# A change to a kernel

A Trainium2 kernel in raw Bass. Each change is traced through the code before it is run; then its result is given, and at the end why.

## The kernel

This version passes the check below. Parts that the changes do not touch are left out, as marked.

~~~python
from contextlib import ExitStack
import concourse.bass as bass
from concourse import mybir
F32 = mybir.dt.float32
F16 = mybir.dt.float16
BF16 = mybir.dt.bfloat16
I32 = mybir.dt.int32
ALU = mybir.AluOpType
ACT = mybir.ActivationFunctionType
AX = mybir.AxisListType
B, T, D = 32, 256, 128
P = 128
TT = T // P
NT = B * TT
H, DH = 16, 8
HG = 4
# ... lines 17 to 41 left out
def program(nc, a, out):
    ctx = ExitStack()
    with ctx:
# ... lines 45 to 50 left out
        x_sb = sb("x_sb", [P, NT, D])
        hTr = sb("hT", [P, NT * RW])
        hT = hTr[:, 0:NT * P]
# ... lines 54 to 74 left out
        logit = [sb("logit0", [P, NT, E0]), sb("logit1", [P, NT, E1])]
        blank = shared[:, 2 * NJ * T:2 * NJ * T + 4 * RW].rearrange("p (n c) -> p n c", c=RW)
        comb3 = [sb("comb3_0", [P, NT, 3, E0], BF16)]
# ... lines 78 to 83 left out
        toki = sb("toki", [P, NT], I32)
# ... lines 85 to 87 left out
        slot = sb("slot", [P, NT, 2], I32)
# ... lines 89 to 106 left out
        zdp = sb("zdp", [P, NT, 1])
# ... lines 108 to 111 left out
        identb = sb("identb", [P, P], BF16)
        ones = sb("ones", [P, 1])
        spare = sb("spare", [P, CH])
        maskQ = sb("maskQ", [P, P], BF16)
# ... lines 116 to 124 left out
        stats = sb("stats", [P, NT, 6])
        mean = sb("mean", [P, NT])
        rstd = sb("rstd", [P, NT])
        away = sb("away", [P, NT])
        dev = sb("dev", [P, NT])
        var = sb("var", [P, NT])
# ... lines 131 to 134 left out
        rt = sb("rt", [P, NT, E0])
        rank = sb("rank", [P, NT, E0])
        rt1 = rt[:].rearrange("p n e -> p (n e)")[:, 0:QN * E1].rearrange("p (n e) -> p n e", e=E1)
        rank1 = rank[:].rearrange("p n e -> p (n e)")[:, 0:QN * E1].rearrange("p (n e) -> p n e", e=E1)
        rm = sb("rm", [P, NT, 1])
        kt = sb("kt", [P, NT, 1])
# ... lines 141 to 154 left out
        mx = sb("mx", [P, TT, NJ, HG])
# ... lines 156 to 183 left out
        OP = pb("OP", [P, 2, 512])
        M = pb("M", [P, 2, 512])
        bank = [SP[0][:, 0, :], SP[0][:, 1, :], SP[1][:, 0, :], SP[1][:, 1, :],
                OP[:, 0, :], OP[:, 1, :], M[:, 0, :], M[:, 1, :]]
        g_dram = [nc.dram_tensor(f"g_dram{n}", (B, D), F32, kind="Internal").ap() for n in range(4)]
        gate_dram = nc.dram_tensor("gate_dram", (HG, B, NJ), F32, kind="Internal").ap()
# ... lines 190 to 196 left out
        row_out, row_in, gate_out, gate_in = sem("row_out"), sem("row_in"), sem("gate_out"), sem("gate_in")
# ... lines 198 to 202 left out
        def sems(kind, n, names):
            return {k: sem(f"{kind}{n}_{k}") for k in names.split()}
        norm_s = [sems("norm", 0, "stat z zT h x gelu"),
                  sems("norm", 1, "gelu rexp wload0 wload1 whi wlo")]
        att_s = [sems("att", 0, "proj qkv sq guess rn scaled hi lo turned0 turned1 turned2 vs score exp pv o aT wo wr x var stat z zT h low lg xin"),
                 sems("att", 1, "init stat z2 z2T ha proj raw hi lo vs turned0 turned1 turned2 again0 again1 again2 mfill mred mrow score exp sel pv o aT wo wr x "
# ... lines 209 to 225 left out
        CHUNKS = 4
        CHOSEN = [b1_ + 5 for _, b1_ in PARTS_B]
        def part_of(n):
            q = [b0 <= n < b1_ for b0, b1_ in PARTS_B].index(True)
            return q, n - PARTS_B[q][0]
        def sent_rows(q):
            return 16 * 2 * TT * sum(b1_ - b0 for b0, b1_ in PARTS_B[q % 2:q + 1:2])
        def z3_at(n):
# ... lines 234 to 240 stand in the diff
                return (shared[:] if c < 2 else ksT[:].rearrange("p a j t -> p (a j t)").bitcast(F32))[:, at:at + COLS[0] // 2]
            return free[:, (c % 2) * COLS[l] // 2:(c % 2 + 1) * COLS[l] // 2]
        def weight_part(l, c, part):
            return w16[l][:, c // 2, part, (c % 2) * COLS[l] // 2:(c % 2 + 1) * COLS[l] // 2]
        @block.sync
        def _(sp):
            def weights(l):
                s = norm_s[1]
                for c in range(CHUNKS):
                    if l and c >= 2:
                        sp.wait_ge(s["wlo"], CHUNKS * l + c - 1)
                    sp.dma_start(stage(l, c), a[f"w{c // 2 + 1}_{l}"][:, (c % 2) * COLS[l] // 2:(c % 2 + 1) * COLS[l] // 2]
# ... lines 253 to 258 left out
            for i in range(8):
                sp.dma_start(x_sb[:, i * 8:i * 8 + 8, :], xd[:, i * 8:i * 8 + 8, :]).then_inc(x_in[i], 16)
# ... lines 261 to 264 left out
            def spread(n):
                sp.wait_ge(row_out, 64)
                sp.dma_start(rows[:].rearrange("p b d -> p (b d)"),
                             g_dram[n].rearrange("b d -> (b d)").partition_broadcast(P)).then_inc(row_in, 16)
            spread(0)
            sp.wait_ge(gl_fin, 1)
            sp.dma_start(gate_dram.rearrange("g b j -> b g j"), gs[:].rearrange("b (g j) -> b g j", g=HG)).then_inc(gate_out, 16)
            sp.wait_ge(gate_out, 16)
            for g in range(HG):
                sp.dma_start(gateG[32 * g:32 * g + 32].rearrange("p b j -> p (b j)"),
                             gate_dram[g].rearrange("b j -> (b j)").partition_broadcast(32)).then_inc(gate_in, 16)
# ... lines 276 to 290 left out
            for e in range(E1):
                n = HROWS // BLK // E1
                sp.dma_start(hd[:, n * e:n * e + n, :], blank.rearrange("p n c -> p (n c)").unsqueeze(1).to_broadcast([P, n, 4 * RW])
# ... lines 294 to 306 left out
            def turn_again(b):
                for part, pieces in enumerate((((0, 0, NJ), (1, 0, NJ // 2)), ((1, NJ // 2, NJ),))):
# ... lines 309 to 311 left out
                    for t, j0, j1 in pieces:
                        sp.dma_start(qs3[b % 3][:, j0:j1, t * P:(t + 1) * P],
                                     st2[b % 2][:, 0, t * H + HG * j0:t * H + HG * j1].rearrange("p h f d -> p (h f d)"),
# ... lines 315 to 342 left out
            for c in range(NT // 4):
# ... lines 344 to 347 left out
                if c >= 3:
                    sp.wait_ge(k["done"], c - 2)
                    sp.dma_start(od[:, 4 * (c - 3):4 * (c - 2), :], x_sb[:, 4 * (c - 3):4 * (c - 2), :]).then_inc(y_out, 16)
            for c in range(NT // 4 - 3, NT // 4):
                sp.wait_ge(k["done"], c + 1)
                sp.dma_start(od[:, 4 * c:4 * c + 4, :], x_sb[:, 4 * c:4 * c + 4, :]).then_inc(y_out, 16)
            sp.wait_ge(y_out, 16 * NT // 4)
            phase(sp, 5)
        @block.gpsimd
        def _(pool):
            one_s = ones[:, 0:1].to_broadcast([P, T])
            def weight_low(c):
                s = norm_s[1]
                pool.wait_ge(s["whi"], c + 1)
                pool.tensor_tensor(weight_part(0, c, 1), stage(0, c), weight_part(0, c, 0),
                                   ALU.subtract).then_inc(s["wlo"], 1)
            pool.memset(ident[:], 0.0)
            pool.memset(maskQ[:], 0.0)
# ... lines 366 to 369 left out
            pool.affine_select(out=maskQ[:], in_=maskQ[:], compare_op=ALU.is_ge, fill=NEG,
# ... lines 371 to 373 left out
            pool.tensor_copy(identb[:], ident[:])
# ... lines 375 to 382 left out
            pool.iota(toki[:], pattern=[[1, NT]], base=0, channel_multiplier=NT)
# ... lines 384 to 405 left out
            def causal():
# ... lines 407 to 417 left out
                def low(b):
                    pool.wait_ge(s["hi"], b + 1)
                    heads = qkv[:, 0:2].rearrange("p w t (h d) -> p w (t h) d", d=DH)
                    pool.tensor_tensor(st2[b % 2][:, 0, :, 1, :], heads[:, 0], st2[b % 2][:, 0, :, 0, :], ALU.subtract)
                    pool.tensor_tensor(st2[b % 2][:, 1, :, 2, :], heads[:, 1], st2[b % 2][:, 1, :, 0, :],
                                       ALU.subtract).then_inc(s["lo"], 1)
                def place_v(b):
                    if b >= 3:
                        pool.wait_ge(s["pv"], CH * (b - 2))
                    pool.tensor_tensor(vs3[b % 3][:, :, :, 0:DH].rearrange("p t h d -> p (t h) d"),
                                       qkv[:, 2].rearrange("p t (h d) -> p (t h) d", d=DH),
                                       one_s[:, 0:T].rearrange("p (n d) -> p n d", d=DH), ALU.mult).then_inc(s["vs"], 1)
# ... lines 430 to 436 left out
                for b in range(2):
                    low(b)
                    place_v(b)
                q = n = 0
                for b in range(B):
                    for u in range(CH):
                        select(b, u)
                        if u == 1 and b + 2 < B:
                            low(b + 2)
                            place_v(b + 2)
# ... lines 447 to 456 left out
            def spread_y():
# ... lines 458 to 464 left out
                for c in range(NT // 4):
                    pool.wait_ge(k[f"yin{c % 4}"], 32 * (c // 4 + 1))
                    pool.tensor_tensor(yb[:, c % 4, 0], yb[:, c % 4, 0], yb[:, c % 4, 1], ALU.add).then_inc(k["sum"], 1)
            def dense():
# ... lines 469 to 482 left out
                def lengths(b):
                    pool.wait_ge(s["guess"], b + 1)
                    newton(rn[:, b % 2], n2[:, b % 2], nt[:]).then_inc(s["rn"], 1)
                def place_v(b):
                    pool.wait_ge(s["qkv"], b + 1)
                    if b >= 3:
                        pool.wait_ge(s["pv"], CH * (b - 2))
                    pool.tensor_tensor(vsd[b % 3][:, :, :, 0:DH].rearrange("p t h d -> p (t h) d"),
                                       qkvd[b % 2][:, 2].rearrange("p t (h d) -> p (t h) d", d=DH),
                                       one_s[:, 0:T].rearrange("p (n d) -> p n d", d=DH), ALU.mult).then_inc(s["vs"], 1)
                def deviation(c):
                    at = slice(2 * TT * c, 2 * TT * c + 2 * TT)
                    pool.wait_ge(s["var"], c + 1)
                    newton(rstd[:, at], var[:, at], dev[:, at])
                    pool.drain()
                    pool.tensor_tensor(away[:, at], mean[:, at], rstd[:, at], ALU.mult).then_inc(s["stat"], 1)
# ... lines 499 to 507 stand in the diff
                        deviation((b - 3) // 2)
                    if b + 2 < B:
                        place_v(b + 2)
                    if b >= 4:
# ... lines 512 to 519 stand in the diff
                    low(n)
            def experts(l, E):
                s = exp_s[l]
                def one(g, par):
                    for e in range(1, E):
# ... lines 525 to 541 left out
        def _(act):
# ... lines 543 to 548 left out
            def weight_high(l, c):
                s = norm_s[1]
                act.wait_ge(s[f"wload{c % 2}"], 32 + (16 * (c // 2 + 1) if l else 0))
                act.activation(weight_part(l, c, 0), stage(l, c), ACT.Copy, scale=WSCALE)
                act.drain()
                act.activation(stage(l, c), stage(l, c), ACT.Copy, scale=WSCALE).then_inc(s["whi"], 1)
            def norm(b):
                s = norm_s[0]
                act.wait_ge(s["zT"], b + 1)
                act.activation(hT[:, b * T:(b + 1) * T], bank[b % 2][:, 0:T], ACT.Identity,
                               bias=modT[0][:, SA, b:b + 1], scale=modT[0][:, CA, b:b + 1]).then_inc(s["h"], 1)
            def gate(b):
                s = norm_s[0]
                act.wait_ge(s["x"], b + 1)
# ... lines 563 to 580 stand in the diff
                    act.wait_ge(s["qkv"], b + 1)
                    if b:
                        act.wait_ge(s["guess"], b)
                    act.activation(sq[:], qkvd[b % 2][:, 0:2], ACT.Square).then_inc(s["sq"], 1)
                def high(b):
                    act.wait_ge(s["scaled"], b + 1)
                    if b >= 2:
                        act.wait_ge(s[f"turned{(b - 2) % 3}"], 64 * ((b - 2) // 3 + 1))
                    heads = qkvd[b % 2][:, 0:2].rearrange("p w t (h d) -> p w (t h) d", d=DH)
                    wide = [P, TT * H, 2, DH]
                    act.activation(std[b % 2][:, 0, :, 0:3:2, :], heads[:, 0].unsqueeze(2).to_broadcast(wide), ACT.Copy)
                    act.activation(std[b % 2][:, 1, :, 0:2, :], heads[:, 1].unsqueeze(2).to_broadcast(wide),
                                   ACT.Copy).then_inc(s["hi"], 1)
# ... lines 594 to 599 left out
                def normal(n):
                    act.wait_ge(s["stat"], n // 2 + 1)
                    if n:
                        act.wait_ge(s["zT"], n)
                    for t in range(TT):
                        k = TT * n + t
                        last = act.activation(z[:, 0, t, :], x_sb[:, k, :], ACT.Identity, bias=away[:, k:k + 1],
                                              scale=rstd[:, k:k + 1])
                    last.then_inc(s["z"], 1)
                def enter(n):
                    act.wait_ge(s["zT"], n + 1)
                    if n >= 2:
                        act.wait_ge(s["lg"], n - 1)
                        act.wait_ge(s["low"], n - 1)
                    for dst in (h16[:, 0, n], hcur[:, n % 2, :]):
# ... lines 615 to 630 stand in the diff
                    exp(b, 2)
                    if b + 2 < B:
                        high(b + 2)
                    exp(b, 3)
                    exp(b, 4)
                    if b + 3 < B:
                        square(b + 3)
                    if b >= 3:
                        normal(b - 3)
                    exp(b, 5)
                    exp(b, 6)
# ... lines 642 to 647 stand in the diff
            def router():
                s = norm_s[1]
                act.wait_ge(s["rexp"], 1)
                act.activation(rt[:], rt[:], ACT.Exp).then_inc(s["gelu"], 1)
            def causal():
                s, r = att_s[1], rt_s
                def scaled(dst, tile):
                    return act.activation(dst, x_sb[:, tile, :], ACT.Identity, bias=away[:, tile:tile + 1],
                                          scale=rstd[:, tile:tile + 1])
# ... lines 657 to 676 left out
                def high(b):
                    act.drain()
                    if b >= 2:
                        act.wait_ge(s[f"again{(b - 2) % 3}"], 48 * ((b - 2) // 3 + 1))
                    heads = qkv[:, 0:2].rearrange("p w t (h d) -> p w (t h) d", d=DH)
                    wide = [P, TT * H, 2, DH]
                    act.activation(st2[b % 2][:, 0, :, 0:3:2, :], heads[:, 0].unsqueeze(2).to_broadcast(wide), ACT.Copy)
                    act.activation(st2[b % 2][:, 1, :, 0:2, :], heads[:, 1].unsqueeze(2).to_broadcast(wide),
                                   ACT.Copy).then_inc(s["hi"], 1)
# ... lines 686 to 716 left out
                act.wait_ge(s["stat"], 1)
# ... lines 718 to 721 left out
                for b in range(2):
                    raw(b)
                    high(b)
                z2(2)
                enter(2)
                for b in range(B):
                    exp(b, 0)
                    if b + 2 < B:
                        raw(b + 2)
                        high(b + 2)
                    if b - 1 in CHOSEN:
                        route_exp(CHOSEN.index(b - 1))
# ... lines 734 to 749 left out
                for n in range(B - 5, B + 1):
# ... lines 751 to 756 left out
                    if B - 4 <= n < B:
                        weight_high(1, n - (B - 4))
# ... lines 759 to 814 left out
        def _(dve):
            def first_stats(chunks):
                for i in chunks:
                    dve.wait_ge(x_in[i], 16)
                    for k in range(8):
                        dve.bn_stats(stats[:, 8 * i + k, :], x_sb[:, 8 * i + k, :])
# ... lines 821 to 825 left out
            def rsqrt(y, x, t):
                guess(y, x)
                for _ in range(3):
# ... lines 829 to 835 left out
            def statistics(at=slice(0, NT)):
                m, d, v, raw = mean[:, at], dev[:, at], var[:, at], stats[:, at, :]
                dve.tensor_tensor(m, raw[:, :, 1], raw[:, :, 4], ALU.add)
                dve.tensor_tensor(d, raw[:, :, 1], raw[:, :, 4], ALU.subtract)
                dve.tensor_tensor(v, raw[:, :, 2], raw[:, :, 5], ALU.add)
                dve.drain()
                dve.tensor_scalar(m, m, 0.5, None, ALU.mult)
                dve.tensor_tensor(d, d, d, ALU.mult)
                dve.tensor_scalar(v, v, 1.0 / D, LN_EPS, ALU.mult, ALU.add)
                dve.drain()
                dve.scalar_tensor_tensor(v, d, 0.25, v, ALU.mult, ALU.add)
                dve.drain()
                rsqrt(rstd[:, at], v, d)
            def tile_stats(k, tiles):
                for t in range(tiles):
                    dve.bn_stats(stats[:, k + t, :], x_sb[:, k + t, :])
# ... lines 852 to 869 left out
            def gains():
                dve.wait_ge(g_mm, 1)
                for l in range(2):
                    dve.tensor_copy(graw[:, 2 * l:2 * l + 2, :].rearrange("p n d -> p (n d)"), bank[4 + l][0:B, 2 * D:4 * D])
                dve.drain()
                flat = [v.rearrange("p n d -> p (n d)") for v in (graw, gsign, gmag)]
                dve.tensor_scalar(flat[1], flat[0], 0.0, 2.0, ALU.is_ge, ALU.mult)
                dve.scalar_tensor_tensor(flat[2], flat[0], -1.0, flat[0], ALU.mult, ALU.max)
                dve.drain()
                dve.tensor_scalar(flat[2], flat[2], 0.25, None, ALU.max)
                dve.drain()
                dve.scalar_tensor_tensor(flat[0], flat[1], -1.0, flat[2], ALU.add, ALU.mult).then_inc(g_fin, 1)
            def blanks():
                dve.wait_ge(rt_s["blank"], 1)
                dve.tensor_copy(bidf[:], bidx[:])
                dve.memset(blank[:, :, D:D + 1], float(B * T))
                dve.memset(blank[:, :, D + 3:D + 4], -1.0)
                for g in range(NBLK):
                    dve.tensor_scalar(offg[:, g, :], offi[:], float(g * BLK), None, ALU.add)
                dve.memset(seen[:], 0.0)
                dve.drain().then_inc(rt_s["blank"], 1)
            def bias_rows():
                dve.wait_ge(w_in, 16 * len(LOADS))
                b2w = oT[0:2].rearrange("p j t -> p (j t)")
                dve.tensor_scalar(b2w, b2w, WSCALE, None, ALU.mult)
                dve.drain()
# ... lines 896 to 910 stand in the diff
                dve.wait_ge(gl_exp, 1)
                dve.tensor_scalar(gl[:], gl[:], 1.0, None, ALU.add)
                dve.drain()
                dve.scalar_tensor_tensor(gs[:], gs[:], 1.0, gl[:], ALU.add, ALU.mult)
# ... lines 915 to 929 stand in the diff
                s = att_s[0]
                def take(b):
                    if b >= 2:
                        dve.wait_ge(s["vs"], b - 1)
                    for t in range(TT):
                        dve.wait_ge(s["proj"], TT * b + t + 1)
                        last = dve.tensor_tensor(qkvd[b % 2][:, :, t, :], M[:, t, 0:3 * D].rearrange("p (w d) -> p w d", w=3),
                                                 bqkv[:].rearrange("p (w d) -> p w d", w=3), ALU.add)
                    last.then_inc(s["qkv"], 1)
                def lengths(b):
                    x, y = n2[:, b % 2], rn[:, b % 2]
                    dve.wait_ge(s["sq"], b + 1)
                    dve.tensor_reduce(x.unsqueeze(2), sq[:].rearrange("p w t (h d) -> p (w t h) d", d=DH), AX.X, ALU.add)
                    dve.drain()
                    dve.tensor_scalar(x, x, NORM_EPS ** 2, None, ALU.max)
                    dve.drain()
                    guess(y, x).then_inc(s["guess"], 1)
                def unit(b):
                    heads = qkvd[b % 2][:, 0:2].rearrange("p w t (h d) -> p (w t h) d", d=DH)
                    dve.wait_ge(s["rn"], b + 1)
                    dve.tensor_tensor(heads, heads, rn[:, b % 2].unsqueeze(2).to_broadcast([P, 2 * TT * H, DH]),
                                      ALU.mult).then_inc(s["scaled"], 1)
                def low(b):
                    dve.wait_ge(s["hi"], b + 1)
                    heads = qkvd[b % 2][:, 0:2].rearrange("p w t (h d) -> p w (t h) d", d=DH)
                    wide = [P, TT * H, 2, DH]
                    for w, dst in enumerate((std[b % 2][:, 0, :, 1:4:2, :], std[b % 2][:, 1, :, 2:4, :])):
                        last = dve.tensor_tensor(dst, heads[:, w].unsqueeze(2).to_broadcast(wide),
                                                 std[b % 2][:, w, :, 0:1, :].to_broadcast(wide), ALU.subtract)
                    last.then_inc(s["lo"], 1)
                def tail_t(b, i):
                    dve.wait_ge(s["pv"], CH * b + 4 * i + 4)
                    dve.transpose(oT[:, 2 * i:2 * i + 2, :].rearrange("p j t -> p (j t)"), OP[:, i, :]).then_inc(s["o"], 1)
                def tail_n(b):
# ... lines 964 to 966 left out
                    dve.tensor_tensor(r4, r4, gateG[:, b, :].unsqueeze(2).unsqueeze(3).to_broadcast([P, NJ, T // 32, 1]), ALU.mult)
                    dve.drain()
                    dve.tensor_tensor(an[:].rearrange("p (s j) d -> p j s d", j=NJ), o4[:, :, :, 0:DH],
                                      r4.to_broadcast([P, NJ, T // 32, DH]), ALU.mult)
                    dve.drain()
                    dve.transpose(aT[:], an[:].rearrange("p n d -> p (n d)")).then_inc(s["aT"], 1)
                def tail_w(b):
                    dve.wait_ge(s["wo"], b + 1)
                    w = OP[:, 1, T:T + TT * D].rearrange("p (t d) -> p t d", t=TT)
                    dve.tensor_tensor(ao[:], w, bo[:].unsqueeze(1).to_broadcast([P, TT, D]), ALU.add).then_inc(s["wr"], 1)
                def tail_g(b):
                    dve.drain()
                    dve.tensor_tensor(ao[:], ao[:], rows[:, b:b + 1, :].to_broadcast([P, TT, D]), ALU.mult)
                def tail_x(b):
                    dve.drain()
                    xs = x_sb[:, TT * b:TT * b + TT, :]
                    dve.tensor_tensor(xs, xs, ao[:], ALU.add).then_inc(s["x"], 1)
                def variance(c):
                    at = slice(2 * TT * c, 2 * TT * c + 2 * TT)
# ... lines 986 to 991 left out
                    dve.tensor_scalar(mean[:, at], mv[:, :, 0], -1.0, None, ALU.mult)
                    dve.drain()
                    guess(rstd[:, at], v).then_inc(s["var"], 1)
                def extra(n):
                    nx, par = NX[1], n % 2
                    dve.wait_ge(s["lg"], n + 1)
                    dve.tensor_tensor(xt[:, par], M[:, 1, 0:TT * nx].rearrange("p (t x) -> p t x", t=TT),
                                      bx[1][:].unsqueeze(1).to_broadcast([P, TT, nx]), ALU.add).then_inc(s["xin"], 1)
                def depth(n):
                    nx, par = NX[1], n % 2
                    dve.drain()
                    dve.tensor_copy(logit[0][:, TT * n:TT * n + TT, :], xt[:, par, :, 0:E0])
# ... lines 1004 to 1029 stand in the diff
                    if b + 2 < B:
                        unit(b + 2)
                    if b + 3 < B:
                        take(b + 3)
                    if b:
                        tail_w(b - 1)
                    if b + 2 < B:
                        low(b + 2)
                    if b:
                        tail_g(b - 1)
                    if b + 3 < B:
                        lengths(b + 3)
# ... lines 1042 to 1057 left out
                tile_stats(NT - TT, TT)
# ... lines 1059 to 1062 left out
            def causal():
                s, r = att_s[1], rt_s
                dve.drain()
                statistics()
                dve.scalar_tensor_tensor(away[:], mean[:], -1.0, rstd[:], ALU.mult, ALU.mult)
                dve.drain().then_inc(s["stat"], 1)
# ... lines 1069 to 1074 left out
                def max_row(b, part):
                    at = (slice(0, 3 * H // 2), slice(3 * H // 2, 2 * H))[part]
                    dve.drain()
                    dve.wait_ge(s[f"turned{b % 3}"], 64 * (b // 3 + 1))
                    dve.tensor_scalar(st2[b % 2][:, 0, at, 3, 0:1], mx[:].rearrange("p t j g -> p (t j g)")[:, at].unsqueeze(2),
                                      -1.0 / MSHIFT, None, ALU.mult).then_inc(s["mrow"], 1)
                def tail_t(b, i):
                    dve.wait_ge(s["pv"], CH * b + 4 * i + 4)
                    dve.transpose(oT[:, 2 * i:2 * i + 2, :].rearrange("p j t -> p (j t)"), OP[:, i, :]).then_inc(s["o"], 1)
# ... lines 1084 to 1087 left out
                def tail_n(b, j):
                    dve.tensor_tensor(an[:].rearrange("p (s j) d -> p j s d", j=NJ)[:, 2 * j:2 * j + 2],
                                      o4[:, 2 * j:2 * j + 2, :, 0:DH],
                                      r4[:, 2 * j:2 * j + 2].to_broadcast([P, 2, T // 32, DH]), ALU.mult)
# ... lines 1092 to 1094 left out
                def tail_w(b):
                    dve.wait_ge(s["wo"], b + 1)
                    w = OP[:, 1, T:T + TT * D].rearrange("p (t d) -> p t d", t=TT)
                    dve.tensor_tensor(ao[:], w, rows[:, b:b + 1, :].to_broadcast([P, TT, D]), ALU.mult).then_inc(s["wr"], 1)
                def tail_x(b):
                    dve.drain()
                    xs = x_sb[:, TT * b:TT * b + TT, :]
# ... lines 1102 to 1105 left out
                def stats3(c):
                    at = slice(8 * c, 8 * c + 8)
                    dve.drain()
                    dve.wait_ge(s["z2"], 4 * c + 4)
                    statistics(at)
                    dve.scalar_tensor_tensor(away[:, at], mean[:, at], -1.0, rstd[:, at], ALU.mult, ALU.mult)
                    dve.drain().then_inc(s["stat3"], 1)
                def low3(n):
# ... lines 1114 to 1116 left out
                    dve.tensor_tensor(hh[:, n % 2, 1, :], hcur[:, n % 2, :], hh[:, n % 2, 0, :],
                                      ALU.subtract).then_inc(s["lo3"], 1)
                def logits(n):
                    dve.wait_ge(s["lg"], n + 1)
                    dve.tensor_tensor(logit[1][:, TT * n:TT * n + TT, :],
                                      M[:, 0, 0:TT * E1].rearrange("p (t x) -> p t x", t=TT),
                                      bx[3][:].unsqueeze(1).to_broadcast([P, TT, E1]), ALU.add).then_inc(s["xin"], 1)
                dve.wait_ge(row_in, 48)
# ... lines 1125 to 1128 left out
                for b in range(B):
# ... lines 1130 to 1150 left out
                    if b - 1 in CHOSEN:
                        ranks(CHOSEN.index(b - 1))
# ... lines 1153 to 1157 left out
                    if b in CHOSEN:
                        choose(CHOSEN.index(b))
                    if b - 1 in CHOSEN:
                        place(CHOSEN.index(b - 1))
# ... lines 1162 to 1172 left out
                for n in range(B - 5, B):
# ... lines 1174 to 1177 left out
                    else:
                        weight_low(n - (B - 4))
# ... lines 1180 to 1186 left out
            def weight_low(c):
                s = norm_s[1]
                dve.wait_ge(s["whi"], CHUNKS + c + 1)
                dve.tensor_tensor(weight_part(1, c, 1), stage(1, c), weight_part(1, c, 0), ALU.subtract).then_inc(s["wlo"], 1)
            def choose(q):
# ... lines 1192 to 1196 left out
                order = desc[:].unsqueeze(1).to_broadcast(wide)
                src = L
                for k in range(2):
# ... lines 1200 to 1202 left out
                    dve.tensor_tensor(top[k], src, (best, second_l[:, 0:n])[k].to_broadcast(wide), ALU.is_equal)
# ... lines 1204 to 1208 left out
                    dve.tensor_tensor(top[k], top[k], kt[:, 0:n].to_broadcast(wide), ALU.is_equal)
# ... lines 1210 to 1220 left out
                dve.tensor_tensor(second[:, 0:n], second_l[:, 0:n], best, ALU.subtract).then_inc(r["m2"], 1)
                dve.drain().then_inc(r["sel"], 1)
                dve.tensor_reduce(nblk[:].unsqueeze(2), picked.rearrange("p n e -> p e n"), AX.X, ALU.add)
                dve.drain()
                dve.tensor_tensor(seen[:], seen[:], nblk[:], ALU.add)
            def ranks(q):
# ... lines 1227 to 1229 left out
                dve.tensor_tensor(rank1[:, 0:n], M[:, 0, 0:n * E1].rearrange("p (n e) -> p n e", e=E1),
                                  base_e[:].unsqueeze(1).to_broadcast([P, n, E1]), ALU.add).then_inc(r["posE"], 1)
# ... lines 1232 to 1295 left out
            def blocks():
                k = blk_s
                def take(g):
                    dve.wait_ge(k["xT"], g + 1)
                    if g >= 2:
                        dve.wait_ge(k["hid"], F1 * (g - 1))
                    dve.tensor_copy(hg[:, g % 2].rearrange("p v n -> p (v n)"), bank[6 + g % 2].bitcast(F16)).then_inc(k["xE"], 1)
# ... lines 1303 to 1316 left out
                def low(g, f):
                    dve.wait_ge(k["relu"], F1 * g + f + 1)
                    dve.tensor_tensor(hid1[:, g % 2, f, 1, :], relu[:, f, :], hid1[:, g % 2, f, 0, :],
                                      ALU.subtract).then_inc(k["lo"], 1)
                def leave(g):
                    dve.wait_ge(k["y"], g + 1)
                    dve.tensor_tensor(ys[:, g % 4], bank[4 + g % 2].rearrange("p (n d) -> p n d", d=D),
                                      gain[:, g % 4].unsqueeze(2).to_broadcast([P, 4, D]), ALU.mult).then_inc(k["yE"], 1)
                take(0)
                for g in range(NBLK):
                    targets(g)
                    low(g, 0)
                    low(g, 1)
                    low(g, 2)
                    if g + 1 < NBLK:
                        take(g + 1)
                    low(g, 3)
# ... lines 1334 to 1336 left out
                dve.wait_ge(row_in, 64)
                for c in range(NT // 4):
                    dve.wait_ge(k["sum"], c + 1)
                    y = yb[:, c % 4, 0].rearrange("p (b t) d -> p b t d", t=TT)
                    for b in range(2):
                        dve.tensor_tensor(xo[:, 2 * b:2 * b + 2, :], y[:, b], rows[:, 2 * c + b:2 * c + b + 1, :].to_broadcast([P, TT, D]), ALU.mult)
                    dve.drain().then_inc(k["comb"], 1)
                    xs = x_sb[:, 4 * c:4 * c + 4, :]
                    dve.tensor_tensor(xs, xs, xo, ALU.add)
                    dve.drain().then_inc(k["done"], 1)
            def route(n, l, E):
                s = norm_s[n]
# ... lines 1349 to 1361 left out
                for o in range(E - 1):
                    n_after = E - 1 - o
                    beats.append(cmp[:, at:at + NT * n_after].rearrange("p (n e) -> p n e", e=n_after))
                    at += NT * n_after
                    dve.tensor_tensor(beats[o], L[:, :, o:o + 1].to_broadcast([P, NT, n_after]),
# ... lines 1367 to 1375 left out
                dve.tensor_tensor(rank[:, :, 0:E], rank[:, :, 0:E], rt[:, :, 0:E], ALU.subtract)
                dve.drain()
                kept = kt[:].to_broadcast([P, NT, E]) if l == 0 else None
# ... lines 1379 to 1382 left out
                dve.tensor_tensor(rt[:, :, 0:E], L[:], rm[:].to_broadcast([P, NT, E]), ALU.subtract)
# ... lines 1384 to 1391 left out
                dve.tensor_tensor(rt[:, :, 0:E], rt[:, :, 0:E], rm[:].to_broadcast([P, NT, E]), ALU.mult)
                for part in range(3):
                    dve.drain()
                    dve.tensor_copy(comb3[l][:, :, part, :], rt[:, :, 0:E])
                    if part < 2:
                        dve.drain()
                        dve.tensor_tensor(rt[:, :, 0:E], rt[:, :, 0:E], comb3[l][:, :, part, :], ALU.subtract)
                each = slice(0, 3 * E)
# ... lines 1400 to 1405 left out
                dve.tensor_copy(pick[l][:], pk.unsqueeze(2).to_broadcast([3 * E, E, P]))
            def experts(l, E, F):
# ... lines 1408 to 1412 left out
                def low(g, e):
                    for f in range(F):
                        k = e * F + f
                        dve.wait_ge(s["relu"], E * F * g + k + 1)
                        dve.tensor_tensor(hid[:, e % 2, f, 1, :], relu[:, k % 4, :], hid[:, e % 2, f, 0, :],
                                          ALU.subtract).then_inc(s["lo"], 1)
# ... lines 1419 to 1433 left out
                def finish(g, first=False):
# ... lines 1435 to 1437 left out
                    for k in range(2):
                        v = bank[7].rearrange("p (t d) -> p t d", d=D)[:, 2 * k:2 * k + 2, :]
                        dve.scalar_tensor_tensor(xo[:, 2 * k:2 * k + 2, :], v, 1.0 / WSCALE,
                                                 rows[:, bass.ds(2 * g + k, 1), :].to_broadcast([P, TT, D]),
                                                 ALU.mult, ALU.mult)
                    dve.drain()
                    xs = x_sb[:, bass.ts(g, GT), :]
                    dve.tensor_tensor(xs, xs, xo, ALU.add).then_inc(s["done"], 1)
                def one(g, par, prev=True, nxt=True, first=False):
                    for e in range(E):
                        low(g, e)
# ... lines 1449 to 1465 left out
                if l == 0:
                    dve.drain()
                    tile_stats(NT - GT, GT)
# ... lines 1469 to 1471 left out
            dve.wait_ge(row_in, 32)
# ... lines 1473 to 1480 left out
        def _(pe):
# ... lines 1482 to 1496 left out
            def norm(b):
                s = norm_s[0]
# ... lines 1499 to 1503 left out
                last.then_inc(s["zT"], 1)
            def gate(b):
                s = norm_s[0]
                pe.wait_ge(s["h"], b + 1)
                if b >= 2:
                    pe.wait_ge(s["gelu"], b - 1)
                pe.matmul(bank[2 + b % 2][0:HID, 0:T], wx[0][:], hT[:, b * T:(b + 1) * T],
                          start=True, stop=True).then_inc(s["x"], 1)
# ... lines 1512 to 1521 stand in the diff
                    if b:
                        pe.wait_ge(s["qkv"], b)
                    if b >= 7:
                        pe.wait_ge(s["xin" if t else "h"], b - 6)
                    pe.matmul(M[:, t, 0:3 * D], hT[:, b * T + t * P:b * T + (t + 1) * P], wqkv[0][:],
                              start=True, stop=True).then_inc(s["proj"], 1)
# ... lines 1528 to 1541 left out
                def values(b, u):
# ... lines 1543 to 1550 left out
                    for k in range(TT):
                        for i in range(2):
                            g = 2 * (u % 2) + i
                            c = (j % 2) * T
                            last = pe.matmul(OP[32 * g:32 * g + 32, j // 2, c:c + T],
                                             vsd[b % 3][:, k, HG * j + g, :],
                                             pt[:, u % 4, i, k * T:k * T + T],
                                             start=(k == 0), stop=(k == TT - 1),
                                             skip_group_check=True, tile_position=(0, 32 * g))
                    last.then_inc(s["pv"], 1)
                def tail_wo(b):
                    pe.wait_ge(s["aT"], b + 1)
                    to = OP[:, 1, T:T + TT * D]
# ... lines 1564 to 1567 left out
                def turn(n):
# ... lines 1569 to 1574 left out
                    last.then_inc(s["zT"], 1)
                def router(n):
                    nx = NX[1]
                    pe.wait_ge(s["h"], n + 1)
                    if n:
                        pe.wait_ge(s["xin"], n)
                    for t in range(TT):
# ... lines 1582 to 1597 stand in the diff
                        if CH * b + u >= 2:
                            values((CH * b + u - 2) // CH, (u - 2) % CH)
                        if u == 1 and b + 3 < B:
                            for t in range(TT):
                                project(b + 3, t)
# ... lines 1603 to 1614 left out
            def experts(l, E, F):
                s = exp_s[l]
                PARTS = [(0, 0), (0, 1), (1, 0)]
                def weights(g, par, first=False):
                    if not first:
                        pe.wait_ge(s["done"], g - 2)
                    for t in range(GT):
                        last = pe.transpose(bank[7][0:3 * E, 0:GTOK // 2].bitcast(BF16)[:, t * P:(t + 1) * P],
                                            comb3[l][:, GT * g + t].rearrange("p r e -> p (r e)"), identb[:])
# ... lines 1624 to 1678 left out
            def causal():
# ... lines 1680 to 1693 left out
                def project(b, t):
                    if t == 0:
                        pe.wait_ge(s["ha"], b + 1)
                        if b == 0:
                            pe.wait_ge(s["ha"], 2)
                        if b == 1:
                            pe.wait_ge(s["raw"], 1)
                        for q, at in enumerate(CHOSEN):
                            if b - 4 == at:
                                pe.wait_ge(r["posE"], q + 1)
                    else:
                        if b == 1:
                            pe.wait_ge(s["raw"], 2)
                        if b >= 2:
                            pe.wait_ge(s["mred"], 12 * (b - 1))
                        if b >= 8:
                            pe.wait_ge(s["h3"], b - 7)
                    pe.matmul(M[:, t, 0:3 * D], ha2[:, b % 2, t * P:(t + 1) * P], wqkv[1][:],
                              start=True, stop=True).then_inc(s["proj"], 1)
                def fill(b, k):
# ... lines 1714 to 1722 left out
                    if k < 4:
                        v = to.rearrange("p (j k) -> p j k", j=4)
                        pe.matmul(v[:, :, :], identb[:], maskQ[:].unsqueeze(1).to_broadcast([P, 4, P]),
                                  start=True, stop=False, skip_group_check=True)
                        js, q0, kn = range(4), 0, P
                    else:
                        v = to.rearrange("p (j k) -> p j k", j=2)
                        pe.matmul(v[:, :, P:T], identb[:], maskQ[:].unsqueeze(1).to_broadcast([P, 2, P]),
                                  start=True, stop=False, skip_group_check=True)
                        js, q0, kn = (2 * (k // 4) - 2, 2 * (k // 4) - 1), P, T
                    for n, j in enumerate(js):
                        last = pe.matmul(v[:, n, :], qs3[b % 3][32 * g:32 * g + 3 * DH, j, q0:q0 + P],
                                         ks3[b % 3][32 * g:32 * g + 3 * DH, j, 0:kn], start=False, stop=True,
                                         skip_group_check=True, tile_position=(32 * g, 0))
                    last.then_inc(s["mfill"], 1)
                def score(b, u):
# ... lines 1739 to 1744 left out
                    for k in range(TT):
                        q0 = P if k else 0
                        for i in range(2):
                            r0 = 32 * (2 * (u % 2) + i)
                            last = pe.matmul(SP[u % 2][:, i, k * T:k * T + T - q0],
                                             ks3[b % 3][r0:r0 + 32, j, k * P:(k + 1) * P], qs3[b % 3][r0:r0 + 32, j, q0:T],
                                             start=True, stop=True, skip_group_check=True, tile_position=(r0, 0))
                    last.then_inc(s["score"], 1)
                def values(b, u):
# ... lines 1754 to 1761 left out
                    for k in range(TT):
                        q0 = P if k else 0
                        for i in range(2):
                            g = 2 * (u % 2) + i
                            c = (j % 2) * T
                            last = pe.matmul(OP[32 * g:32 * g + 32, j // 2, c + q0:c + T],
                                             vs3[b % 3][:, k, HG * j + g, :],
                                             pt[:, u % 4, i, k * T:k * T + T - q0],
                                             start=(k == 0), stop=(k == TT - 1),
                                             skip_group_check=True, tile_position=(0, 32 * g))
                    last.then_inc(s["pv"], 1)
                def tail_wo(b):
                    pe.wait_ge(s["aT"], b + 1)
                    to = OP[:, 1, T:T + TT * D]
# ... lines 1776 to 1874 left out
            def positions(q):
# ... lines 1876 to 1886 left out
                pe.matmul(to, ones16[:], seen16[:].unsqueeze(1).to_broadcast([P, n, E1]),
                          start=False, stop=True, skip_group_check=True).then_inc(r["pos"], 1)
            def blocks():
                k = blk_s
                PARTS = [(0, 0), (0, 1), (1, 0)]
                def take(g):
                    pe.wait_ge(k[f"in{g % 4}"], 16 * (g // 4 + 1))
                    if g >= 2:
                        pe.wait_ge(k["xE"], g - 1)
                    to = bank[6 + g % 2].bitcast(F16).rearrange("p (v g n) -> p v g n", v=2, g=4)
                    for r in range(4):
                        for v in range(2):
                            last = pe.transpose(to[:, v, r, :], xg[:, g % 4, r, v * D // 2:(v + 1) * D // 2].bitcast(F16), ident16[:])
                    last.then_inc(k["xT"], 1)
# ... lines 1901 to 1997 left out
~~~

## The check

Each version is built for the chip and then run in the instruction-level simulator with its race detector on. The run must end, and the outputs must be finite and agree with the reference within bounds. A version can fail by a data race, a semaphore race, a deadlock, NaN or inf, wrong values, a read of memory that it has not written, or a refusal by the build. The simulator fills memory that was never written with NaN and refuses most reads of bytes that still belong to an earlier tile.

## Change 1, to the kernel above

~~~diff
--- before.py
+++ after.py
@@ -234,7 +234,6 @@
             return z[:, n % 2 if n >= B - 4 else 1]
         def z3_bank(n):
             return bank[n % 2] if n >= B - 5 else M[:, 1]
-        HEAD = 8
         def stage(l, c):
             if l == 0:
                 at = (1536, 7424, 0, 512)[c]
@@ -499,9 +498,23 @@
                 def low(n):
                     pool.wait_ge(s["h"], n + 1)
                     pool.tensor_tensor(h16[:, 1, n], hcur[:, n % 2, :], h16[:, 0, n], ALU.subtract).then_inc(s["low"], 1)
-                for b in range(2):
-                    lengths(b)
-                    place_v(b)
+                def ln(b):
+                    n = norm_s[0]
+                    pool.wait_ge(n["stat"], 1 if b < 12 else 2)
+                    if b >= 2:
+                        pool.wait_ge(n["zT"], b - 1)
+                    for t in range(TT):
+                        k = slice(TT * b + t, TT * b + t + 1)
+                        last = pool.tensor_scalar(z[:, b % 2, t, :], x_sb[:, TT * b + t, :], mean[:, k], rstd[:, k],
+                                                  ALU.subtract, ALU.mult)
+                    last.then_inc(n["z"], 1)
+                for b in range(B):
+                    ln(b)
+                    if b == 13:
+                        lengths(0)
+                        place_v(0)
+                lengths(1)
+                place_v(1)
                 lengths(2)
                 for b in range(B):
                     if b >= 3 and b % 2:
@@ -512,8 +525,8 @@
                         low(b - 4)
                     if b + 3 < B:
                         lengths(b + 3)
-                    if b < CHUNKS:
-                        weight_low(b)
+                    if 1 <= b <= CHUNKS:
+                        weight_low(b - 1)
                 low(B - 4)
                 deviation(B // 2 - 1)
                 for n in range(B - 3, B):
@@ -563,18 +576,16 @@
                 act.activation(gact[:, b % 2], bank[2 + b % 2][0:HID, 0:T], ACT.Gelu, bias=bx[0][:, 0:1],
                                accum_out=gsum[:, b:b + 1]).then_inc(s["gelu"], 1)
             def gates(n):
-                if n:
-                    gate(n - 1)
                 if n < B:
                     norm(n)
+                if n >= 2:
+                    gate(n - 2)
             def sigmoid():
                 act.wait_ge(gl_in, 1)
                 act.activation(gl[:], gl[:], ACT.Exp, scale=-1.0)
                 act.activation(gs[:], gst[:], ACT.Exp, scale=-1.0)
                 act.drain().then_inc(gl_exp, 1)
             act.wait_ge(mod_cp, 2)
-            for n in range(HEAD):
-                gates(n)
             def dense():
                 s = att_s[0]
                 def square(b):
@@ -615,16 +626,13 @@
                         last = act.activation(dst, M[:, 0, 0:T], ACT.Identity, bias=modT[0][:, SB, n:n + 1],
                                               scale=modT[0][:, CB, n:n + 1])
                     last.then_inc(s["h"], 1)
-                steps = [(square, 0), (square, 1), (high, 0), (square, 2), (high, 1)]
-                for n in range(HEAD, B + 1):
+                steps = {9: [(square, 0)], 17: [(square, 1)], 20: [(high, 0)], 26: [(square, 2)]}
+                for n in range(B + 2):
                     gates(n)
-                    k = n - HEAD
-                    if k % 4 == 1 and k // 4 < 5:
-                        step, b = steps[k // 4]
+                    for step, b in steps.get(n, []):
                         step(b)
-                for c in range(CHUNKS):
-                    weight_high(0, c)
                 sigmoid()
+                high(1)
                 for b in range(B):
                     exp(b, 0)
                     exp(b, 1)
@@ -642,6 +650,8 @@
                     if b >= 3:
                         enter(b - 3)
                     exp(b, 7)
+                    if b < CHUNKS:
+                        weight_high(0, b)
                 for n in range(B - 3, B):
                     normal(n)
                     enter(n)
@@ -896,15 +906,6 @@
                 dve.tensor_copy(b2r[:], b2w)
                 dve.drain()
                 dve.scalar_tensor_tensor(b2r[:], b2r[:], ident[0:2, 1:2], b2w, ALU.mult, ALU.subtract)
-            def ln(b):
-                s = norm_s[0]
-                if b >= 2:
-                    dve.wait_ge(s["zT"], b - 1)
-                for t in range(TT):
-                    k = slice(TT * b + t, TT * b + t + 1)
-                    last = dve.tensor_scalar(z[:, b % 2, t, :], x_sb[:, TT * b + t, :], mean[:, k], rstd[:, k],
-                                             ALU.subtract, ALU.mult)
-                last.then_inc(s["z"], 1)
             def static_gate():
                 dve.wait_ge(gl_mm, 1)
                 dve.scalar_tensor_tensor(gl[:], bank[4][0:B, 0:H], 1.0 / T, bg2[:], ALU.mult, ALU.add).then_inc(gl_in, 1)
@@ -915,15 +916,12 @@
                 dve.drain()
                 dve.reciprocal(gs[:], gs[:]).then_inc(gl_fin, 1)
             conditions()
-            first_stats(range(2))
+            blanks()
+            first_stats(range(3))
             dve.drain()
-            statistics(slice(0, 16))
+            statistics(slice(0, 24))
+            dve.drain().then_inc(norm_s[0]["stat"], 1)
             modulations()
-            for b in range(HEAD):
-                ln(b)
-            first_stats(range(2, 8))
-            dve.drain()
-            statistics(slice(16, NT))
             o4 = oT[:].rearrange("p j (s c) -> p j s c", c=32)
             r4 = rs[:].rearrange("p (j s) o -> p j s o", j=NJ)
             def dense():
@@ -1004,26 +1002,32 @@
                     for t in range(TT):
                         dve.scalar_tensor_tensor(xt[:, par, t, E0:nx], xt[:, par, t, E0:nx], 0.0, dpw2[:],
                                                  ALU.max, ALU.mult, accum_out=zdp[:, TT * n + t, :])
-                steps = {1: [(take, 0)], 3: [(lengths, 0)], 5: [(take, 1)], 7: [(lengths, 1)], 8: [(unit, 0)], 10: [(low, 0)],
-                         12: [(take, 2)], 14: [(lengths, 2)], 16: [(unit, 1)], 18: [(low, 1)]}
-                for n in range(HEAD, B):
-                    ln(n)
-                    for step, b in steps.get(n - HEAD, []):
-                        if step is take:
-                            dve.drain()
-                        step(b)
-                    if n - HEAD == 6:
-                        gains()
-                dve.drain()
+                first_stats(range(3, 6))
+                take(0)
+                first_stats(range(6, 8))
+                lengths(0)
+                dve.drain()
+                statistics(slice(24, NT))
+                dve.drain().then_inc(norm_s[0]["stat"], 1)
+                take(1)
+                lengths(1)
+                unit(0)
+                low(0)
+                gains()
+                dve.drain()
+                take(2)
+                lengths(2)
                 bias_rows()
-                blanks()
                 static_gate()
-                dve.drain()
-                dve.wait_ge(gate_in, 16 * HG)
-                dve.wait_ge(row_in, 16)
+                unit(1)
+                low(1)
+                dve.drain()
                 for b in range(B):
                     if b >= 4:
                         extra(b - 4)
+                    if b == 1:
+                        dve.wait_ge(gate_in, 16 * HG)
+                        dve.wait_ge(row_in, 16)
                     if b:
                         tail_t(b - 1, 1)
                         tail_n(b - 1)
@@ -1512,10 +1516,8 @@
             def gates(n):
                 if n < B:
                     norm(n)
-                if n:
-                    gate(n - 1)
-            for n in range(HEAD):
-                gates(n)
+                if n >= 2:
+                    gate(n - 2)
             def dense():
                 s = att_s[0]
                 def project(b, t):
@@ -1582,16 +1584,18 @@
                         last = pe.matmul(M[:, 1, t * nx:(t + 1) * nx], hcur[:, n % 2, t * P:(t + 1) * P], wx[1][:],
                                          start=True, stop=True)
                     last.then_inc(s["lg"], 1)
-                for n in range(HEAD, B + 1):
+                for n in range(B + 2):
                     gates(n)
-                    k = n - HEAD
-                    if k in (0, 4, 11):
+                    if n in (4, 11, 20):
                         for t in range(TT):
-                            project((0, 4, 11).index(k), t)
+                            project((4, 11, 20).index(n), t)
                 pe.wait_ge(norm_s[0]["gelu"], B)
                 pe.wait_ge(g_fin, 1)
                 pe.matmul(bank[4][0:B, 0:H], gsum[:], wg2[:], start=True, stop=True).then_inc(gl_mm, 1)
                 pe.wait_ge(gl_in, 1)
+                for _ in range(12):
+                    pe.matmul(OP[:, 1, :].rearrange("p (n q) -> p n q", n=4), identb[:],
+                              maskQ[:].unsqueeze(1).to_broadcast([P, 4, P]), start=True, stop=True, skip_group_check=True)
                 for b in range(B):
                     for u in range(CH):
                         score(b, u)
~~~

### Trace

1. The hunks in order.
 - `HEAD` is deleted.
 - Pool: `ln(b)` is new. It waits on `norm_s[0]["stat"]` and `["zT"]`, writes `z[:, b % 2]` and increments `["z"]`. `lengths(0)`/`place_v(0)` sit after `ln(13)`; `weight_low` moves one trip later.
 - Act: `gates` runs norm(n), gate(n-2); the steps move to n = 9, 17, 20, 26; `high(1)` follows `sigmoid()`; `weight_high(0, b)` goes into the main loop.
 - DVE: `ln` is removed, `blanks()` comes earlier, statistics become 24+40 tiles with two `stat` increments, and the `gate_in`/`row_in` waits move to b = 1.
 - PE: `gates` is reordered, projections run at n = 4, 11, 20, and twelve matmuls go into `OP[:, 1, :]` (bank 5).

2. `HEAD`: every printed use is removed with it (act, dve, pe). Nothing printed still names it.

3. Does `ln` see finished statistics? `first_stats(range(3))` covers tiles 0..23; `statistics(slice(0, 24))` is followed by `dve.drain().then_inc(norm_s[0]["stat"], 1)`. Batch b reads tiles 2b, 2b+1, so b = 11 ends at tile 23 and `1 if b < 12 else 2` fits exactly. b = 12 reads tile 24 after the second increment, which follows `statistics(slice(24, NT))` and its drain. `x_sb` is covered too: DVE waited on `x_in[i]` before each increment. The name `stat` exists in `sems("norm", 0, ...)`, and the two increments come from one engine in order.

4. Reuse of `z`: ln(2) waits zT ≥ 1, so slot 0 has been transposed; ln(31) waits zT ≥ 30, batch 29 in slot 1. The later `normal(0)` on Act comes after its own norm(31) waited zT 32. The operands are fp32 SBUF with [P,1] scalars and no PSUM, so GpSimd's lack of PSUM access is not an issue. The Trainium skill does not say that GpSimd refuses pointer scalars.

5. The removed `ln` also carried an order: z came from DVE after `modulations()`. Can PE now overwrite a bank `modulations` still reads? norm(0) and norm(1) write banks 0 and 1. gate(0) waits h ≥ 1, and Act reaches h only after `act.wait_ge(mod_cp, 2)`, so banks 2, 3 and M are ordered. For banks 0 and 1 the body of `modulations` and PE's opening lines are left out. `gains` reads `bank[4 + l][0:B, 2 * D:4 * D]`, which leaves the lower columns of banks 4 and 5 for something else; nothing printed puts a modulation in bank 0 or 1. This stays unproved, with no printed conflict.

6. Deadlock over the prologue, by values.
 - ln(0..11) needs stat 1 only. PE project(0) at n = 4 follows gate(2), which waited h ≥ 3. DVE take(0) sees proj 1, 2 and sets qkv 1.
 - Act at n = 9 runs square(0), giving sq 1; DVE lengths(0) sets guess 1, then stat 2. Up to here Pool needed no guess.
 - Pool runs ln(12), ln(13), lengths(0) (rn 1), place_v(0) (vs 1), then ln(14) on.
 - PE project(1) at n = 11 waits qkv 1; DVE take(1) sets qkv 2. Act square(1) at n = 17 waits qkv 2 and guess 1; DVE lengths(1) sets guess 2.
 - unit(0) waits rn 1, met. low(0) waits hi 1: Act high(0) at n = 20 waits scaled 1, met.
 - take(2) waits vs 1 and proj 5, 6: PE at n = 20 waits qkv 2, met. lengths(2) waits sq 3: Act at n = 26 needs qkv 3 and guess 2, met.

7. The rest of the prologue. PE finishes gate(31) at n = 33, waits gelu 32 and g_fin (from `gains`, already run), and issues gl_mm. DVE static_gate raises gl_in; Act sigmoid answers gl_exp. DVE unit(1) waits rn 2: Pool lengths(1) follows ln(31) and needs guess 2, met. Act high(1) waits scaled 2, and low(1) waits hi 2. Pool lengths(2) needs guess 3, set before. No cycle appears in the printed waits. The writers of `g_dram` are left out, so a Pool wait on g_fin before `dense` is neither shown nor assumed.

8. Buffer reuse in those steps. take(2) overwrites `qkvd[0]`: square(0) finished (sq), place_v(0) finished (vs 1), high(0) finished (hi 1), and DVE's low(0) is followed by `dve.drain()`. lengths(2) rewrites `n2[:, 0]`, `rn[:, 0]`: Pool's newton ended at rn 1, and unit(0) raised `scaled`, which high(0) waited for. The drain before take(0) is gone; it reads `M` and `bqkv`, and whether DVE writes `bqkv` is in left-out lines, but nothing printed does.

9. gates(n) with gate(n-2): PE and Act use the same order. At n = 2, norm(2) then gate(0); gate(0) on PE waits h 1 and on Act x 1. Bank 2 + b % 2 is guarded by gelu b-1. At n = 32 and 33 only gate(30) and gate(31) run; `range(B + 2)` covers all 32.

10. `weight_high(0, b)` after exp(b, 7) and `weight_low(b - 1)` at Pool b = 1..4. Pool b = 1 first runs place_v(3), waiting pv ≥ 8, i.e. values(0, 7), which needs exp(0, 7); Act then goes straight to weight_high(0, 0), so whi 1 comes. At Pool b = 4, low(0) waits h 1 from enter(0) at Act b = 3, and weight_low(3) waits whi 4 at the end of that trip. All close. Do the stages live long enough? weight_low(3) already read its stage at b = 3, after buffers cycling by two or three had gone round. stage(0, 0) starts at float 1536 of `shared`. The offsets 0 and 512 in ksT suggest a width of 512, which ends at 2048, exactly where `blank` (2·4·256) starts.

11. `blanks()` early: it waits `blank` ≥ 1, raised elsewhere in left-out code, and writes `blank`, which by step 10 does not meet a stage. A later writer of that range in the prologue is not printed.

12. The twelve matmuls: identb and maskQ are BF16, and 4·128 = 512 fp32 columns fill one bank. Bank 5's reader `gains` ended before g_fin, which PE waited for; static_gate reads bank 4. The Pool setup writing identb and maskQ precedes Pool's ln, whose z increments PE waited for. The result is overwritten by later `start=True` groups, consistent with first_mm clearing the bank's bits and overwriting, as the Trainium skill's PSUM page has it.

13. The moved `gate_in`/`row_in` waits: at b = 1 they stand before tail_n(0), the first printed use of `gateG`, and before tail_g(0), the first printed use of `rows`. At b = 0 neither runs.

14. Weighing: no fault follows from the printed lines. The riskiest new access is Pool's `ln`, closed by the two `stat` increments after drains; what remains is the lost order between `modulations` and norm(0), norm(1). The forecast is a pass, with a data race there as the main alternative.

Verdict before the run: it passes the check (chance of passing: 70 in 100).

### Result

The version passed the check. It also gave the right result on a Trainium2 chip.

## Why change 1 passed

A near version deadlocked:

~~~text
DeadlockException: Deadlock detected!
simulate(): machine quiescent with 12 timeline(s) still parked — deadlock:
  Core 0: DVE waits for PL, PL waits for PE, PE waits for ACT, ACT waits for DVE.
  Core 0: DVE is stuck at I-10990 (EventSemaphore, just before kernel.py:934): att0_vs (Sem151) is 0 and must be >= 1. PL I-1551 (TensorTensor, kernel.py:489) would add 1, but comes 2 instructions after I-1548, where PL is stuck; 31 more instructions would add to it.
[cut]
~~~

From that version to this one:

~~~diff
--- before.py
+++ after.py
@@ -513,5 +513,5 @@
                     if b == 13:
                         lengths(0)
-                place_v(0)
+                        place_v(0)
                 lengths(1)
                 place_v(1)
~~~

The easiest place to break is Pool's new job. It now feeds z to the norm chain and also owes DVE `att0_vs`, because `take(2)` runs `dve.wait_ge(s["vs"], b - 1)`, that is vs ≥ 1, before reusing `qkvd[0]`. The line that keeps it right is `place_v(0)` under `if b == 13:`, ahead of `ln(14)`. Its own wait, qkv ≥ 1, is met by `take(0)` long before.

The near version put `place_v(0)` after `ln(31)`. DVE stopped at vs ≥ 1, as the message says. Act's `square(2)` at n = 26 then waits qkv 3, which only `take(2)` raises, so h stops at 27. PE's `gate(27)` waits h ≥ 28, and the unprinted waits of PE's `norm` likely stop it sooner, at `norm(29)`, with zT at 29. `ln(31)` needs zT ≥ 30.

The stuck Pool instruction is likely held by that wait: the message puts I-1551, the write of `place_v(0)`, 2 instructions after I-1548, and the two `tensor_scalar` writes of `ln(31)` come just before `place_v(0)`. The engine cycle comes from the message, the values from the code. In the kernel before the change Pool had no `ln`, so `place_v(0)` followed `lengths(0)` directly.

The rule, from the code: an increment must not sit behind work that needs it on the same in-order queue.

The trace in hindsight. The forecast was right, and step 6 decided it. It puts `place_v(0)` (vs 1) before `ln(14)` and then finds `take(2)`'s vs 1 met and `square(2)`'s qkv 3 supplied. It did not ask what a later `place_v(0)` would do, and the last step named Pool's `ln`, closed by the `stat` increments, as the riskiest access, with the order of `modulations` as what remained. Step 5 (order of `modulations` against banks 0 and 1), step 8 (`bqkv`), step 10's width of 512 and step 11's later writer of `blank` rested on left-out lines or a guess; the pass shows the checker met no fault there. The correct chip result was a separate run.

To carry over. When a producer loop moves onto an engine that also signals its consumers, find the trip at which each consumer first needs that signal, and check that the signal is issued before the loop's waits come to depend on that consumer.
